# A change to a kernel

A Trainium2 kernel in raw Bass. Each change is traced through the code before it is run; then its result is given, and at the end why.

## The inputs

From the reference program:

~~~python
kernel_name = 'mk_flamingo_gated_d2_seqx_r4_7be636'
~~~

The reference program's inputs, by name, type and shape:

~~~text
x: float32 [16, 112, 256]
ctx_1024: float32 [16, 375, 256]
mask_BxS2_ik0: int32 [16, 375]
g_xattn: float32 [2]
g_ffn: float32 [2]
L0_xattn_ln_t_g: float32 [256]
L0_xattn_ln_t_b: float32 [256]
L0_xattn_ln_a_g: float32 [256]
L0_xattn_ln_a_b: float32 [256]
L0_xattn_Wq: float32 [256, 256]
L0_xattn_bq: float32 [256]
L0_xattn_Wk: float32 [256, 256]
L0_xattn_bk: float32 [256]
L0_xattn_Wv: float32 [256, 256]
L0_xattn_bv: float32 [256]
L0_xattn_ln_p_g: float32 [256]
L0_xattn_ln_p_b: float32 [256]
L0_ffn_router_DE: float32 [256, 8]
L0_ffn_w1_eDF: float32 [8, 256, 704]
L0_ffn_w3_eDF: float32 [8, 256, 704]
L0_ffn_w2_eFD: float32 [8, 704, 256]
L0_ffn_ws1_DF: float32 [256, 704]
L0_ffn_ws3_DF: float32 [256, 704]
L0_ffn_ws2_FD: float32 [704, 256]
L1_xattn_w1_w: float32 [256, 256]
L1_xattn_w1_b: float32 [256]
L1_xattn_w2_w: float32 [256, 512]
L1_xattn_w2_b: float32 [256]
L1_ffn_Wr: float32 [256, 8]
L1_ffn_rb: float32 [8]
L1_ffn_W1: float32 [8, 256, 512]
L1_ffn_W2: float32 [8, 512, 256]
L1_ffn_W3: float32 [8, 256, 512]
L1_ffn_Ws1: float32 [256, 512]
L1_ffn_Ws2: float32 [512, 256]
L1_ffn_Ws3: float32 [256, 512]
~~~

## The kernel

This version passes the check below. Parts that the changes do not touch are left out, as marked.

~~~python
from contextlib import ExitStack
import concourse.bass as bass
from concourse import mybir
F32 = mybir.dt.float32
I32 = mybir.dt.int32
ACT = mybir.ActivationFunctionType
ALU = mybir.AluOpType
AX_X = mybir.AxisListType.X
P = 128
NB, T, S, D = 16, 112, 375, 256
# ... lines 11 to 16 stand in the diff
BIG = 3.0e38
# ... lines 18 to 24 stand in the diff
        self.FC = -(-F // P)
# ... lines 26 to 30 left out
    def rows(self, c):
        return min(P, self.F - c * P)
LAYERS = (Layer(0, 704, 1), Layer(1, 512, 2))
class Arena:
    def __init__(self, *parts):
        self.parts = [[t, a, b] for t, a, b in parts]
    def take(self, *shape):
        n = 1
        for s in shape:
            n *= s
        for part in self.parts:
            t, a, b = part
            if a + n <= b:
                part[1] = a + n
                v = t[:, a:a + n]
                if len(shape) == 2:
                    v = v.rearrange("p (a b) -> p a b", a=shape[0])
                if len(shape) == 3:
                    v = v.rearrange("p (a b c) -> p a b c", a=shape[0], b=shape[1])
                if len(shape) == 4:
                    v = v.rearrange("p (a b c d) -> p a b c d", a=shape[0], b=shape[1], c=shape[2])
                return v
        raise ValueError("arena is full")
class Count:
    def __init__(self, sem, start=0):
        self.sem, self.start = sem, start
    def at(self, value):
        return value + self.start if self.start else value
class Steps:
    def __init__(self, count):
        self.sem, self.n, self.base = count.sem if count else None, 0, 0
# ... lines 62 to 66 left out
def due(value):
    return not isinstance(value, int) or value > 0
def upto(value, most):
    return min(value, most) if isinstance(value, int) else value
def has(b, n=NB):
    return not isinstance(b, int) or 0 <= b < n
def tile_of(t, b):
    return t[0:T, bass.ds(b, 1), :].rearrange("p a d -> p (a d)")
def flamingo(nc, x, ctx, mask, g_xattn, g_ffn, ln_t_g, ln_t_b, ln_a_g, ln_a_b, Wq, bq, Wk, bk, Wv, bv, ln_p_g,
# ... lines 76 to 79 left out
    router_w = (router0, router1)
    stack = ExitStack()
    with stack:
        def sb(name, cols, dt=F32):
            return stack.enter_context(nc.sbuf_tensor(name, [P, cols], dt))
        def sem(name):
            return stack.enter_context(nc.semaphore(name))
        xg = [nc.dram_tensor(f"dispatched{l.n}", [l.tiles * P, ROW], F32, kind="Internal").ap() for l in LAYERS]
        yg = [nc.dram_tensor(f"returned{l.n}", [NB * T * l.K + l.tiles * P, D], F32, kind="Internal").ap()
              for l in LAYERS]
        mask_rows = nc.dram_tensor("mask_rows", [NB, S], F32, kind="Internal").ap()
        xn_rows = [nc.dram_tensor(f"xn_rows{l.n}", [NB, T, D], F32, kind="Internal").ap() for l in LAYERS]
        WCOLS = LAYERS[0].F * 4 * E + LAYERS[0].FC * D * E
        W = sb("expert_weights", WCOLS)
        xs_t = sb("x_stream", NB * D)
        xnT_t = sb("xn_turned", KD * NB * T)
        R = sb("work", 7936)
# ... lines 97 to 99 left out
        ps = stack.enter_context(nc.psum_tensor("ps", [P, 8, 512], F32))
        xs = xs_t[:, :].rearrange("p (b d) -> p b d", b=NB)
# ... lines 102 to 109 left out
        used1 = E * 4 * l1.F + E * l1.FC * D
        spare = (((W, (E - 1) * 4 * l0.F, E * 4 * l0.F), (W, WCOLS - l0.FC * D, WCOLS)), ((W, used1, WCOLS),))
        f = Arena((fixed, 0, 800))
        ident = f.take(P)
        ones = f.take(P)
        before = f.take(T)
        gt_c, bt_c, ga_c, ba_c = f.take(KD), f.take(KD), f.take(KD), f.take(KD)
        bq_c, bk_c, b1_c = f.take(KD), f.take(KD), f.take(KD)
        wqbk, qbias, c0 = f.take(KD), f.take(KD), f.take(1)
        bqbk = f.take(KD)
        gates_raw, tanh_g = f.take(4), f.take(4)
        route_w = [f.take(KD, E), f.take(KD, E)]
        rb_bc = f.take(E)
# ... lines 123 to 135 left out
        def both_layers(name, l, total):
            if name not in kept:
                kept[name] = sem(name)
            return Count(kept[name], total * l.n)
        def one_layer(kind, name, l):
            return Count(sem(f"{kind}{l.n}_{name}"))
# ... lines 142 to 145 left out
        A, B = [], []
# ... lines 147 to 153 stand in the diff
                a.y = ar.take(2, D)
            a.kT = ar.take(2, KD, S)
            if l.n == 0:
                ar = Arena(*spare[0])
                a.mask_add = ar.take(2, S)
            a.probs = ar.take(S)
            a.pT = ar.take(SJ, T)
            a.crossT = ar.take(KD, T)
            a.tT = ar.take(KD, T)
# ... lines 163 to 169 stand in the diff
                a.Aqk, a.Wv, a.gp, a.bp, a.vbias = k.take(KD, D), k.take(KD, D), k.take(D), k.take(D), k.take(D)
                tmp = Arena((xnT_t, 0, KD * NB * T))
                a.Wq_r, a.Wk_r, a.WqT, a.WkT = (tmp.take(KD, D) for _ in range(4))
                a.bvec = tmp.take(KD, P)
# ... lines 174 to 221 left out
            a.xnT_ready = both_layers("a_xnT_ready", l, NB)
# ... lines 223 to 232 stand in the diff
            m = Ffn()
            if l.n == 0:
                m.midT_s = Arena((R, 0, 3072)).take(l.FC, GN)
                m.ws_gu = Arena((R, 3072, 6144)).take(2, KD, l.F)
# ... lines 237 to 248 stand in the diff
            m.tot, m.rank = sar.take(NB, E), sar.take(NB, E)
# ... lines 250 to 318 left out
            m.yscat3 = both_layers("f_yscat3", l, 16 * len(range(3, l0.tiles, 4)))
# ... lines 320 to 326 stand in the diff
        zeros_ready = sem("zeros_ready")
        init_dve = sem("init_dve")
        bias_own = sem("bias_own")
        dve_last = sem("dve_last")
        def load_expert(eng, l, e4, s):
            g_w, u_w, b_w = expert_w[l.n]
            gu = W[:, 0:E * 4 * l.F].rearrange("p (q f) -> p q f", f=l.F)
            q = l.FC * D // 4
            back = W[:, E * 4 * l.F:E * (4 * l.F + l.FC * D)]
            for m_, w in ((0, g_w), (1, u_w)):
                src = w.rearrange("e d f -> (e d) f")[bass.ds(e4 * (D // 4), D), :].rearrange("(k p) f -> p k f", p=P)
                eng.dma_start(gu[:, bass.ds(e4 + 2 * m_, 2)], src).then_inc(s.sem, 16)
            full = l.F // P
            rows = b_w.rearrange("e f d -> (e f) d")
            eng.dma_start(back[:, bass.ds(e4 * q, full * D)].rearrange("p (c d) -> p c d", d=D),
                          rows[bass.ds(e4 * (l.F // 4), full * P), :].rearrange("(c p) d -> p c d", p=P)
                          ).then_inc(s.sem, 16)
            if full < l.FC:
                r = l.rows(full)
                eng.dma_start(back[0:r, bass.ds(e4 * q + full * D, D)], rows[bass.ds(e4 * (l.F // 4) + full * P, r), :]
                              ).then_inc(s.sem, 16)
        DMAS = [3 + (l.F % P > 0) for l in LAYERS]
        def attention_left(eng, l):
            a = A[l.n]
            eng.wait_ge(a.final_read.sem, a.final_read.at(NB))
            eng.wait_ge(a.logits_ready.sem, a.logits_ready.at(NB))
            eng.wait_ge(a.xnT_ready.sem, a.xnT_ready.at(NB))
            if l.n == 0:
                eng.wait_ge(a.x_done.sem, a.x_done.at(NB))
# ... lines 356 to 374 stand in the diff
                body(i, i % 4)
            with eng.Fori(4, l.loop_hi - 3, 4) as r:
                for u in range(4):
                    body(r + u, u)
            for i in range(l.loop_hi, l.tiles + 1):
                body(i, i % 4)
        def load_shared(eng, l):
            a, m = A[l.n], B[l.n]
            g_w, u_w, b_w = shared_w[l.n]
            if l.n == 0:
                eng.wait_ge(a.normed.sem, a.normed.at(NB))
            for k_, w in ((0, g_w), (1, u_w)):
                eng.dma_start(m.ws_gu[:, k_], w.rearrange("(k p) f -> p k f", p=P)).then_inc(m.shared_in.sem, 16)
            if l.n == 0:
                eng.wait_ge(a.scores_done.sem, a.scores_done.at(NB))
            full = l.F // P
            eng.dma_start(m.ws_back[:, 0:full], b_w[0:full * P].rearrange("(c p) d -> p c d", p=P)
# ... lines 392 to 433 stand in the diff
                a = A[l.n]
                if due(b - 1):
# ... lines 436 to 456 stand in the diff
                attention_left(sp, l)
                rows_in, scat = (m.rows_in0, m.rows_in1), (m.scat0, m.scat1)
                def rows(g, h):
                    if due(g - 1):
                        sp.wait_ge(scat[h].sem, scat[h].at(64 * (g // 2) if isinstance(g, int) else 32 * (g - h)))
                    for u in range(4):
                        j = g * (4 // l.K) + u // l.K
                        src = xn_rows[l.n][bass.ds(j, 1)].rearrange("a t d -> t (a d)")
                        sp.dma_start(m.rows[0:T, 4 * h + u, 0:D], src).then_inc(rows_in[h].sem, 16)
# ... lines 466 to 508 left out
            def store(j, u):
                sp.wait_ge(m.fin_ready.sem, m.fin_ready.at(j + 1))
                sp.dma_start(out[bass.ds(j, 1)].rearrange("a t d -> t (a d)"), tile_of(xs, j)).then_inc(m.out_done.sem, 16)
# ... lines 512 to 519 left out
            sp.wait_ge(m.out_done.sem, m.out_done.at(16 * NB))
# ... lines 521 to 559 stand in the diff
                    for h in range(2):
                        nc.scalar.copy(a.w2T[:, 2 * h:2 * h + 2], ps[:, 1 + h, :].rearrange("p (k d) -> p k d", k=KD)
                                       ).then_inc(a.setup_act.sem, 1)
            def attention(l):
                a = A[l.n]
                def body(i, u):
                    if isinstance(i, int):
                        for at, e in ((0, 0), (2, 4), (13, 3), (15, 7)):
                            if i == at and e < E - 1 + l.n:
                                load_expert(act, l, 4 * e, B[l.n].weights_in)
                    elif u == 1:
                        load_expert(act, l, i - 1, B[l.n].weights_in)
                    elif u == 3:
                        load_expert(act, l, i + 13, B[l.n].weights_in)
                    b = i + 2
                    if has(b):
                        act.wait_ge(a.turned.sem, a.turned.at(b + 1))
                        if due(b):
# ... lines 578 to 581 left out
                    if has(b):
                        act.wait_ge(a.xnturn_done.sem, a.xnturn_done.at(b + 1))
                        dst = xn_rows[l.n][bass.ds(b, 1)].rearrange("a t d -> t (a d)")
                        act.dma_start(dst, a.xn[0:T, v % 2]).then_inc((a.rows_out0, a.rows_out1)[v % 2].sem, 16)
# ... lines 586 to 594 left out
                    if has(b):
# ... lines 596 to 599 left out
                        raw = a.probs[0:T] if l.n == 0 else ps[0:T, 4, 0:S]
# ... lines 601 to 633 left out
                    if has(b):
                        act.wait_ge(a.q_done.sem, a.q_done.at(b + 1))
                        bias = qbias if l.n == 0 else b1_c
                        for k in range(KD):
                            ins = nc.scalar.activation(a.qT[:, v % 2, k], ps[:, 3, k * T:(k + 1) * T], ACT.Identity,
                                                       bias=bias[:, k:k + 1],
                                                       scale=ga_c[:, k:k + 1] if l.n == 0 else 1.0)
                        if l.n == 0:
# ... lines 642 to 648 stand in the diff
                nc.scalar.activation(token_w[0:T].rearrange("p b k -> p k b")[:, 0:l.K], m.lw[0:T, 0:l.K], ACT.Sigmoid
                                     ).then_inc(m.gate_ready.sem, 1)
            def shared(l, late=False):
                a, m = A[l.n], B[l.n]
# ... lines 653 to 674 left out
            def routed(l):
# ... lines 676 to 682 left out
                def body(i, u):
                    if has(i, l.tiles):
                        for h in range(l.halves):
                            act.wait_ge(m.rgate_done.sem, m.rgate_done.at(i * l.halves + h + 1))
                            if h == 0:
                                if due(i * l.halves):
                                    act.wait_ge(m.rmid_ready.sem, m.rmid_ready.at(i * l.halves))
                            nc.scalar.activation(m.silu[:, h * l.FH:(h + 1) * l.FH], ps[:, h, 0:l.FH], ACT.Silu
                                                 ).then_inc(m.rsilu_ready.sem, 1)
                    turn(i + 1, u + 1)
                    if has(i, l.tiles):
                        act.wait_ge(m.mturn_done.sem, m.mturn_done.at(i + 1))
                        if due(i):
                            act.wait_ge(m.rout_done.sem, m.rout_done.at(i))
                        nc.scalar.copy(m.midT[:, 0:C1], ps[:, 5, :].rearrange("p (c t) -> p c t", c=C1)
                                       ).then_inc(m.midT_a.sem, 1)
# ... lines 699 to 704 left out
            act.wait_ge(B[0].rout_done.sem, B[0].rout_done.at(LAYERS[0].tiles))
# ... lines 706 to 712 left out
        def _(pe):
# ... lines 714 to 720 stand in the diff
                        for r in range(KD):
                            for c in range(KD):
# ... lines 723 to 739 stand in the diff
                        for k in range(KD):
                            mm(ps[:, 3, dc:dc + 1], a.WkT[:, k, dc * P:(dc + 1) * P], bq_c[:, k:k + 1],
                               start=(k == 0), stop=(k == KD - 1))
                        for k in range(KD):
# ... lines 744 to 752 stand in the diff
                    for r in range(KD):
# ... lines 754 to 761 left out
                    ins.then_inc(a.setup_pe.sem, 1)
                    pe.wait_ge(a.setup_act.sem, a.setup_act.at(3))
            def attention(l):
                a = A[l.n]
                def body(i, u):
# ... lines 767 to 790 left out
                    if has(b):
                        pe.wait_ge(a.xt_ready.sem, a.xt_ready.at(b + 1))
# ... lines 793 to 801 stand in the diff
                        if due(b):
                            pe.wait_ge(a.kT_ready.sem, a.kT_ready.at(b))
# ... lines 804 to 810 stand in the diff
# ... lines 811 to 821 left out
                    if has(b):
                        pe.wait_ge(a.pT_ready.sem, a.pT_ready.at(b + 1))
                        if due(b):
# ... lines 825 to 831 stand in the diff
                    if due(upto(i + 2, NB)):
                        pe.wait_ge(a.q_ready.sem, a.q_ready.at(upto(i + 2, NB)))
                    if isinstance(i, int) and due(upto(b, NB)):
# ... lines 835 to 864 left out
                    if has(b):
# ... lines 866 to 868 left out
                        for j in range(SJ):
# ... lines 870 to 876 stand in the diff
                sel = m.both[0:T].rearrange("p b e -> p (b e)")
                mm(ps[0:T, 4, 0:NB * E], before[0:T], sel, start=True, stop=True)
                mm(ps[0:T, 5, 0:NB * E], ones[0:T, 0:T], sel, start=True, stop=True).then_inc(m.disp_pe.sem, 1)
# ... lines 880 to 930 left out
            def routed(l):
# ... lines 932 to 948 left out
                def body(i, u):
# ... lines 950 to 995 left out
        def _(dve):
            v_ = nc.vector
            v_.memset(mv, 1.0).then_inc(init_dve, 1)
# ... lines 999 to 1024 stand in the diff
                dve.wait_ge(a.setup_dve.sem, a.setup_dve.at(3))
            def attention(l):
                a = A[l.n]
                own, chain = Steps(a.dve_own), Steps(a.dve_chain)
                tanh_a = tanh_g[0:T, l.n:l.n + 1]
                lo = 4
                def body(i, u):
                    if l.n == 0 and isinstance(i, int):
# ... lines 1033 to 1039 stand in the diff
                    def newton(n):
                        if not roots:
                            return
                        dve.wait_ge(chain.sem, chain.total())
                        if n % 3 == 0:
                            v_.scalar_tensor_tensor(newt, guess, -0.5, guess, ALU.mult, ALU.mult
                                                    ).then_inc(chain.sem, chain.one())
                        elif n % 3 == 1:
                            v_.tensor_tensor(newt, newt, uvar, ALU.mult).then_inc(chain.sem, chain.one())
# ... lines 1049 to 1053 left out
                    if has(b):
# ... lines 1055 to 1057 left out
                        else:
                            mask_in = (a.mask_in0, a.mask_in1)[v % 2]
# ... lines 1060 to 1067 left out
                    if has(b) and l.n == 0:
                        dve.wait_ge(own.sem, own.total())
                        v_.scalar_tensor_tensor(smax[0:T], smax[0:T], cq[0:T, v:v + 1], cq[0:T, v:v + 1],
                                                ALU.add, ALU.subtract).then_inc(own.sem, own.one())
# ... lines 1072 to 1077 left out
                    if has(b) and l.n == 1:
                        y_in = (a.y_in0, a.y_in1)[v % 2]
                        dve.wait_ge(y_in.sem, y_in.at(16 * (b // 2 + 1) if isinstance(b, int)
                                                      else 8 * (b - v % 2) + 16))
# ... lines 1082 to 1090 stand in the diff
                        newton(3 + j)
                    if has(b):
# ... lines 1093 to 1095 left out
                        elif isinstance(b, int):
                            dve.wait_ge(x_in[b // 4], 16)
# ... lines 1098 to 1171 left out
                def final(b, v):
# ... lines 1173 to 1179 left out
                    else:
# ... lines 1181 to 1184 left out
                        v_.scalar_tensor_tensor(tile_of(xs, b), ps[0:T, 7, 0:D], rinv[0:T, v:v + 1],
                                                tile_of(xs, b), ALU.mult, ALU.add).then_inc(a.final_read.sem, 1)
                def tail(i, u):
                    b = i + 2
                    if l.n == 1 and has(b):
                        dve.wait_ge(a.xpart_done.sem, a.xpart_done.at(b + 1))
# ... lines 1191 to 1197 stand in the diff
                dve.wait_ge(m.iota_done.sem, m.iota_done.at(4))
# ... lines 1199 to 1247 left out
                src, dst = m.acc, m.acc2
# ... lines 1249 to 1325 left out
            def routed(l):
# ... lines 1327 to 1337 left out
                def body(i, u):
                    if has(i, l.tiles):
                        for h in range(l.halves):
                            dve.wait_ge(m.rsilu_ready.sem, m.rsilu_ready.at(i * l.halves + h + 1))
                            dve.wait_ge(m.rup_done.sem, m.rup_done.at(i * l.halves + h + 1))
                            if h == 0:
                                if due(i):
                                    dve.wait_ge(m.mturn_done.sem, m.mturn_done.at(i))
                            v_.tensor_tensor(m.mid[:, h * l.FH:(h + 1) * l.FH], m.silu[:, h * l.FH:(h + 1) * l.FH],
                                             ps[:, 2 + h, 0:l.FH], ALU.mult).then_inc(m.rmid_ready.sem, 1)
                    out(i - 1, u - 1)
                    if has(i, l.tiles) and l.FC > 4:
                        dve.wait_ge(m.mturn_done.sem, m.mturn_done.at(i + 1))
                        if due(i):
                            dve.wait_ge(m.rout_done.sem, m.rout_done.at(i))
                        v_.tensor_copy(m.midT[:, 4], ps[:, 6, 0:P])
# ... lines 1354 to 1359 stand in the diff
            routed(LAYERS[0])
# ... lines 1361 to 1367 left out
            v_.tensor_scalar(token_w[0:T], token_w[0:T], tanh_g[0:T, 3:4], None, ALU.mult).then_inc(own.sem, own.one())
            dve.wait_ge(own.sem, own.total())
            fin_in = (m.fin_in0, m.fin_in1, m.fin_in2, m.fin_in3)
            def add(j, u):
# ... lines 1372 to 1390 left out
        def _(pool):
            g_ = nc.gpsimd
            g_.memset(ident, 0.0).then_inc(ident_ready, 1)
            g_.memset(ones, 1.0).then_inc(ident_ready, 1)
            pool.wait_ge(ident_ready, 2)
            g_.affine_select(out=ident, in_=ident, compare_op=ALU.not_equal, fill=1.0, base=0, pattern=[[-1, P]],
# ... lines 1397 to 1402 stand in the diff
                g_.iota(pad_rows[l.n], pattern=[[P, l.tiles]], base=NB * T * l.K, channel_multiplier=1
                        ).then_inc(pads_ready, 1)
                pool.wait_ge(pads_ready, l.n + 1)
            def zero_rows(l, zeros, lo, hi):
                rows = xg[l.n].rearrange("(j p) c -> p j c", p=P)
                pool.dma_start(rows[:, lo:hi, 0:D], zeros.unsqueeze(1).to_broadcast([P, hi - lo, D])
                               ).then_inc(dispatch_zeroed[l.n], 16)
                pool.dma_start(rows[:, lo:hi, D:ROW].bitcast(I32), pad_rows[l.n][:, lo:hi].unsqueeze(2),
                               allow_slow_non_contiguous=True).then_inc(dispatch_zeroed[l.n], 16)
            def attention(l):
                a = A[l.n]
                def body(i, u):
                    if l.n == 0 and isinstance(i, int) and i in (1, 2, 3):
                        part = l.tiles // 3
                        zero_rows(l, zero, (i - 1) * part, i * part)
                    b, v = i - 4, u
                    if has(b):
                        pool.wait_ge(a.rstd_ready.sem, a.rstd_ready.at(i + 4))
                        g_.tensor_tensor(a.xn[0:T, v % 2], tile_of(xs, b),
                                         mv[0:T, (u - 1) % 2, 4, 0:1].to_broadcast([T, D]), ALU.subtract
                                         ).then_inc(a.xn_centred.sem, 1)
                        pool.wait_ge(a.xn_centred.sem, a.xn_centred.at(b + 1))
                        g_.tensor_tensor(a.xn[0:T, v % 2], a.xn[0:T, v % 2],
                                         rstd[0:T, (u - 1) % 2, 4:5].to_broadcast([T, D]), ALU.mult
                                         ).then_inc(a.xn_ready.sem, 1)
                    b = i + 3
                    if has(b):
                        offset = a.bp if l.n == 0 else a.b2
                        if l.n == 0 and isinstance(b, int) and b == 0:
                            pool.wait_ge(a.setup_dve.sem, a.setup_dve.at(2))
                        pool.wait_ge(a.xt_ready.sem, a.xt_ready.at(b + 1))
                        g_.tensor_tensor(tile_of(xs, b), tile_of(xs, b), offset[0:T], ALU.add
                                         ).then_inc(a.xb_ready.sem, 1)
                    b, v = i - 5, (u - 5) % 4
                    if has(b):
                        if l.n == 0 and isinstance(b, int) and b == 13:
                            pool.wait_ge(dispatch_zeroed[0], 96)
                        pool.wait_ge(a.xnTb_ready.sem, a.xnTb_ready.at(b + 1))
                        g_.tensor_copy(xnT[:, :, bass.ds(b * T, T)], a.xnTb[:, v % 2]).then_inc(a.xnT_ready.sem, 1)
                        pool.wait_ge(a.xnT_ready.sem, a.xnT_ready.at(b + 1))
# ... lines 1443 to 1449 stand in the diff
                    r = l.rows(c)
# ... lines 1451 to 1454 left out
            def dispatch(l):
# ... lines 1456 to 1469 left out
                def four(g, h):
                    pool.wait_ge(rows_in[h].sem, rows_in[h].at(64 * (g // 2 + 1) if isinstance(g, int)
                                                               else 32 * (g - h) + 64))
                    rows = m.rows[0:T, 4 * h:4 * h + 4]
# ... lines 1474 to 1494 left out
                per = own.n
# ... lines 1496 to 1500 left out
            def routed(l):
                m = B[l.n]
                yscat = (m.yscat0, m.yscat1, m.yscat2, m.yscat3)
                def body(i, u):
                    if has(i, l.tiles):
                        pool.wait_ge(m.y_ready.sem, m.y_ready.at(i + 1))
                        pool.nop(nofuse=True)
                        g_.indirect_dma_start(out=yg[l.n][:, :],
                                              out_offset=bass.IndirectOffsetOnAxis(
                                                  ap=m.g[:, u, D:ROW].bitcast(I32), axis=0),
                                              in_=m.yo[:, u % 2], in_offset=None).then_inc(yscat[u].sem, 16)
# ... lines 1512 to 1554 left out
~~~

## The check

Each version is built for the chip and then run in the instruction-level simulator with its race detector on. The run must end, and the outputs must be finite and agree with the reference within bounds. A version can fail by a data race, a semaphore race, a deadlock, NaN or inf, wrong values, a read of memory that it has not written, or a refusal by the build. The simulator fills memory that was never written with NaN and refuses most reads of bytes that still belong to an earlier tile.

## Change 1, to the kernel above

~~~diff
--- before.py
+++ after.py
@@ -11,6 +11,8 @@
 KD = D // P
 SJ = 3
 SR = S // SJ
+SPLIT = 112
+KV1 = 8
 E = 8
 SCALE = D ** -0.5
 EPS = 1e-5
@@ -18,7 +20,7 @@
 ROW = D + 1
 GT = 4
 GN = GT * T
-FIRST, LOOPED, LAST = -4, 8, NB + 5
+FIRST, LAST = -4, NB + 5
 class Layer:
     def __init__(self, n, F, K):
         self.n, self.F, self.K = n, F, K
@@ -147,7 +149,8 @@
         for l in LAYERS:
             a = Attn()
             ar = Arena((R, 0, 7936), *spare[l.n])
-            a.kv = ar.take(4, SJ, D)
+            a.kv_ring = 4 if l.n == 0 else KV1
+            a.kv = ar.take(a.kv_ring, SJ, D)
             if l.n == 0:
                 a.raw = ar.take(4, SJ, D)
             else:
@@ -163,7 +166,8 @@
             a.qT = ar.take(2, KD, T)
             a.xnTb = ar.take(2, KD, T)
             a.xt = ar.take(2, D)
-            a.cross = ar.take(2, D)
+            if l.n == 0:
+                a.cross = ar.take(2, D)
             a.xn = ar.take(2, D)
             k = Arena((KT, 0, 1792))
             if l.n == 0:
@@ -223,10 +227,7 @@
             a.rstd_ready = both_layers("a_rstd_ready", l, NB + 7)
             a.mask_in0 = both_layers("a_mask_in0", l, 8 * NB)
             a.mask_in1 = both_layers("a_mask_in1", l, 8 * NB)
-            a.raw_in0 = both_layers("a_raw_in0", l, 4 * NB)
-            a.raw_in1 = both_layers("a_raw_in1", l, 4 * NB)
-            a.raw_in2 = both_layers("a_raw_in2", l, 4 * NB)
-            a.raw_in3 = both_layers("a_raw_in3", l, 4 * NB)
+            a.raw_in = [one_layer("a", f"raw_in{u}", l) for u in range(4 if l.n == 0 else KV1)]
             a.rows_out0 = both_layers("a_rows_out0", l, 16 * NB // 2)
             a.rows_out1 = both_layers("a_rows_out1", l, 16 * NB // 2)
             A.append(a)
@@ -237,12 +238,12 @@
                 m.ws_back = Arena((R, 6144, 7936)).take(l.FC, D)
                 m.silu_s = Arena((KT, 0, 1024)).take(2, GN)
             else:
-                far = Arena((W, used1 + 1024, WCOLS))
+                far = Arena((W, used1 + 4096, WCOLS))
                 m.ws_gu = far.take(2, KD, l.F)
                 m.ws_back = far.take(l.FC, D)
                 m.midT_s = far.take(l.FC, GN)
                 m.silu_s = far.take(2, GN)
-                m.fin = far.take(4, 2, D)
+                m.fin = R[:, 1024:3072].rearrange("p (a b c) -> p a b c", a=4, b=2)
             sar = Arena(*spare[0]) if l.n == 0 else Arena((R, 0, 7936))
             m.rows = sar.take(8, ROW)
             m.sel, m.eq, m.oh0, m.oh1, m.both, m.acc, m.acc2 = (sar.take(NB, E) for _ in range(7))
@@ -320,7 +321,9 @@
             B.append(m)
         ident_ready = sem("ident_ready")
         x_in = [sem(f"x_in{i}") for i in range(4)]
+        vectors_in = sem("vectors_in")
         small_in = sem("small_in")
+        wv_in = sem("wv_in")
         tanh_ready = sem("tanh_ready")
         pads_ready = sem("pads_ready")
         dispatch_zeroed = [sem(f"dispatch_zeroed{l.n}") for l in LAYERS]
@@ -356,19 +359,8 @@
             eng.wait_ge(a.xb_ready.sem, a.xb_ready.at(NB))
             for s in (a.rows_out0, a.rows_out1):
                 eng.wait_ge(s.sem, s.at(16 * NB // 2))
-        def loop(eng, body, lo, *steps):
-            for i in range(FIRST, lo):
-                body(i, i % 4)
-            before_loop = [c.n for c, per in steps]
-            with eng.Fori(lo, lo + LOOPED - 3, 4) as r:
-                for c, per in steps:
-                    c.base = (r - lo) * per
-                for u in range(4):
-                    body(r + u, (lo + u) % 4)
-            for (c, per), n in zip(steps, before_loop):
-                assert c.n == n + 4 * per, (c.n - n, per)
-                c.base, c.n = 0, n + LOOPED * per
-            for i in range(lo + LOOPED, LAST):
+        def loop(body):
+            for i in range(FIRST, LAST):
                 body(i, i % 4)
         def run_tiles(eng, l, body, first):
             for i in range(first, 4):
@@ -392,42 +384,40 @@
                           ).then_inc(m.shared_in.sem, 16)
             if full < l.FC:
                 eng.dma_start(m.ws_back[0:l.rows(full), full], b_w[full * P:l.F]).then_inc(m.shared_in.sem, 16)
-        SMALL = 17
+        VECTORS, SMALL = 6, 11
         block = stack.enter_context(nc.Block())
         @block.sync
         def _(sp):
-            a = A[0]
-            sp.dma_start(xs[0:T, 0:4], x[0:4].rearrange("b t d -> t b d")).then_inc(x_in[0], 16)
+            a = a0 = A[0]
+            def x_load(n):
+                sp.dma_start(xs[0:T, 4 * n:4 * n + 4], x[4 * n:4 * n + 4].rearrange("b t d -> t b d")
+                             ).then_inc(x_in[n], 16)
             sp.dma_start(a.mask_i[0:NB], mask).then_inc(a.mask_all.sem, 16)
-            def ctx_load(l, b, u):
+            def ctx_load(l, b):
                 if not has(b):
                     return
                 a = A[l.n]
                 if l.n == 0:
                     if due(b - 3):
                         sp.wait_ge(a.normed.sem, a.normed.at(b - 3))
-                    sp.dma_start(a.raw[0:SR, u % 4], ctx_tile(b)).then_inc(
-                        (a.raw_in0, a.raw_in1, a.raw_in2, a.raw_in3)[u % 4].sem, 16)
+                    dst, landed = a.raw[:, b % 4], a.raw_in[b % 4]
                 else:
-                    if due(b - 3):
-                        sp.wait_ge(a.cross_done.sem, a.cross_done.at(b - 3))
-                    sp.dma_start(a.kv[0:SR, u % 4], ctx_tile(b)).then_inc(
-                        (a.raw_in0, a.raw_in1, a.raw_in2, a.raw_in3)[u % 4].sem, 16)
-            def ctx_tile(b):
-                return ctx[bass.ds(b, 1)].rearrange("a (j s) d -> s (a j) d", s=SR)
-            def mask_load(l, b, u):
-                if l.n == 1 or not has(b):
+                    if due(b + 1 - KV1):
+                        sp.wait_ge(a.cross_done.sem, a.cross_done.at(b + 1 - KV1))
+                    dst, landed = a.kv[:, b % KV1], a.raw_in[b % KV1]
+                rows = ctx[b].rearrange("(p j) d -> p (j d)", j=SJ)
+                flat = dst.rearrange("p j d -> p (j d)")
+                sp.dma_start(flat[0:SPLIT], rows[0:SPLIT]).then_inc(landed.sem, 16)
+                sp.dma_start(flat[SPLIT:SR], rows[SPLIT:SR]).then_inc(landed.sem, 16)
+            def mask_load(l, b):
+                if not has(b):
                     return
                 a = A[l.n]
-                if isinstance(b, int) and b == 0:
-                    sp.wait_ge(a.mask_sum.sem, a.mask_sum.at(1))
-                    sp.dma_start(mask_rows, a.mask_f[0:NB]).then_inc(a.mask_stored.sem, 16)
-                    sp.wait_ge(a.mask_stored.sem, a.mask_stored.at(16))
                 if due(b - 1):
                     sp.wait_ge(a.max_ready.sem, a.max_ready.at(b - 1))
                 row = mask_rows[bass.ds(b, 1), :].rearrange("a s -> (a s)")
                 mask_in = (a.mask_in0, a.mask_in1)
-                sp.dma_start(a.mask_add[0:T, u % 2], row.partition_broadcast(T)).then_inc(mask_in[u % 2].sem, 16)
+                sp.dma_start(a.mask_add[0:T, b % 2], row.partition_broadcast(T)).then_inc(mask_in[b % 2].sem, 16)
             def y_load(l, b, u):
                 if l.n == 0 or not has(b):
                     return
@@ -436,21 +426,34 @@
                     sp.wait_ge(a.x2_done.sem, a.x2_done.at(b - 1))
                 sp.dma_start(a.y[0:T, u % 2], yg[0][bass.ds(b * T, T), :]).then_inc((a.y_in0, a.y_in1)[u % 2].sem, 16)
             def attention(l):
-                def body(i, u):
-                    ctx_load(l, i + (4 if l.n == 0 else 1), u + (4 if l.n == 0 else 1))
-                    y_load(l, i + 4, u + 4)
-                    mask_load(l, i, u)
-                for i in range(-4, 4):
-                    body(i, i % 4)
-                    if l.n == 0 and i in (-2, 0, 2):
-                        n = i // 2 + 2
-                        sp.dma_start(xs[0:T, 4 * n:4 * n + 4], x[4 * n:4 * n + 4].rearrange("b t d -> t b d")
-                                     ).then_inc(x_in[n], 16)
-                with sp.Fori(4, 9, 4) as r:
-                    for u in range(4):
-                        body(r + u, u)
-                for i in range(12, NB):
-                    body(i, i % 4)
+                def body(i):
+                    if i == -4:
+                        for b in range(4):
+                            ctx_load(l, b)
+                    else:
+                        ctx_load(l, i + 7)
+                    y_load(l, i + 4, i % 4)
+                if l.n == 0:
+                    ctx_load(l, 0)
+                    x_load(0)
+                    ctx_load(l, 1)
+                    x_load(1)
+                    ctx_load(l, 2)
+                    sp.wait_ge(a0.mask_sum.sem, a0.mask_sum.at(1))
+                    sp.dma_start(mask_rows, a0.mask_f[0:NB]).then_inc(a0.mask_stored.sem, 16)
+                    sp.wait_ge(a0.mask_stored.sem, a0.mask_stored.at(16))
+                    mask_load(l, 0)
+                    mask_load(l, 1)
+                    ctx_load(l, 3)
+                    x_load(2)
+                    x_load(3)
+                    for i in range(-1, NB):
+                        ctx_load(l, i + 5)
+                        if i >= 0:
+                            mask_load(l, i + 2)
+                else:
+                    for i in range(-4, NB):
+                        body(i)
             def experts(l):
                 a, m = A[l.n], B[l.n]
                 load_shared(sp, l)
@@ -521,39 +524,33 @@
         @block.scalar
         def _(act):
             a0 = A[0]
-            def col(dst, v, s):
-                act.dma_start(dst, v.rearrange("(k p) -> p k", p=P), allow_slow_non_contiguous=True).then_inc(s, 16)
+            def col(dst, v):
+                act.dma_start(dst, v.rearrange("(k p) -> p k", p=P), allow_slow_non_contiguous=True
+                              ).then_inc(vectors_in, 16)
             act.dma_start(a0.Wq_r, Wq.rearrange("(k p) e -> p k e", p=P)).then_inc(a0.consts_in.sem, 16)
             act.dma_start(a0.Wk_r, Wk.rearrange("(k p) e -> p k e", p=P)).then_inc(a0.consts_in.sem, 16)
-            act.dma_start(a0.Wv, Wv.rearrange("(k p) e -> p k e", p=P)).then_inc(a0.consts_in.sem, 16)
-            for dst, v in ((gt_c, ln_t_g), (bt_c, ln_t_b), (ga_c, ln_a_g), (ba_c, ln_a_b), (bq_c, bq), (bk_c, bk),
-                           (b1_c, w1_b)):
-                col(dst, v, small_in)
-            for n in range(2):
-                act.dma_start(gates_raw[:, n:n + 1], g_xattn[n:n + 1].partition_broadcast(P)).then_inc(small_in, 16)
-                act.dma_start(gates_raw[:, 2 + n:3 + n], g_ffn[n:n + 1].partition_broadcast(P)).then_inc(small_in, 16)
-                act.dma_start(route_w[n], router_w[n].rearrange("(k p) e -> p k e", p=P)).then_inc(small_in, 16)
-            act.dma_start(rb_bc, rb.partition_broadcast(P)).then_inc(small_in, 16)
-            act.dma_start(a0.gp, ln_p_g.partition_broadcast(P)).then_inc(small_in, 16)
-            act.dma_start(a0.bp, ln_p_b.partition_broadcast(P)).then_inc(small_in, 16)
-            act.dma_start(a0.vbias, bv.partition_broadcast(P)).then_inc(small_in, 16)
+            for dst, v in ((bt_c, ln_t_b), (ba_c, ln_a_b), (bq_c, bq), (bk_c, bk), (gt_c, ln_t_g), (ga_c, ln_a_g)):
+                col(dst, v)
             def setup(l):
                 a = A[l.n]
                 if l.n == 0:
                     act.wait_ge(a.setup_pe.sem, a.setup_pe.at(1))
                     nc.scalar.copy(a.WqT, ps[:, 0, :].rearrange("p (k d) -> p k d", k=KD)).then_inc(a.setup_act.sem, 1)
                     nc.scalar.copy(a.WkT, ps[:, 1, :].rearrange("p (k d) -> p k d", k=KD)).then_inc(a.setup_act.sem, 1)
-                    act.wait_ge(small_in, 16 * SMALL)
-                    nc.scalar.activation(tanh_g, gates_raw, ACT.Tanh).then_inc(tanh_ready, 1)
+                    act.wait_ge(vectors_in, 16 * VECTORS)
                     act.wait_ge(a.setup_pe.sem, a.setup_pe.at(3))
                     for k in range(KD):
                         nc.scalar.activation(a.Aqk[:, k], ps[:, 2, k * D:(k + 1) * D], ACT.Identity,
                                              scale=gt_c[:, k:k + 1])
+                    act.wait_ge(a.setup_pe.sem, a.setup_pe.at(4))
+                    for k in range(KD):
                         nc.scalar.activation(wqbk[:, k:k + 1], ps[:, 3, 2 + k:3 + k], ACT.Identity,
                                              scale=gt_c[:, k:k + 1])
                         nc.scalar.activation(qbias[:, k:k + 1], ps[:, 3, k:k + 1], ACT.Identity,
                                              scale=ga_c[:, k:k + 1])
                     nc.scalar.copy(c0[0:T], ps[0:T, 3, 4:5]).then_inc(a.setup_act.sem, 1)
+                    act.wait_ge(small_in, 16 * SMALL)
+                    nc.scalar.activation(tanh_g, gates_raw, ACT.Tanh).then_inc(tanh_ready, 1)
                 else:
                     act.wait_ge(a.setup_pe.sem, a.setup_pe.at(1))
                     nc.scalar.copy(a.w1T, ps[:, 0, :].rearrange("p (k d) -> p k d", k=KD)).then_inc(a.setup_act.sem, 1)
@@ -642,7 +639,7 @@
                             ins = nc.scalar.activation(cq[0:T, v:v + 1], ps[0:T, 3, 256:257], ACT.Identity,
                                                        bias=c0[0:T])
                         ins.then_inc(a.q_ready.sem, 1)
-                loop(act, body, 5)
+                loop(body)
             def gates(l):
                 m = B[l.n]
                 act.wait_ge(m.lk_ready.sem, m.lk_ready.at(1))
@@ -714,7 +711,7 @@
             mm = nc.tensor.matmul
             def setup(l):
                 a = A[l.n]
-                pe.wait_ge(a.consts_in.sem, a.consts_in.at(16 * (3 if l.n == 0 else 2)))
+                pe.wait_ge(a.consts_in.sem, a.consts_in.at(32))
                 if l.n == 0:
                     pe.wait_ge(ident_ready, 4)
                     for n, w in ((0, a.Wq_r), (1, a.Wk_r)):
@@ -723,17 +720,18 @@
                                 ins = nc.tensor.transpose(ps[:, n, c * D + r * P:c * D + (r + 1) * P],
                                                           w[:, r, c * P:(c + 1) * P], ident)
                     ins.then_inc(a.setup_pe.sem, 1)
+                    pe.wait_ge(vectors_in, 16 * VECTORS)
+                    for n, w, offset in ((0, a.Wq_r, bt_c), (1, a.Wk_r, ba_c)):
+                        for c in range(KD):
+                            for k in range(KD):
+                                ins = mm(ps[:, 4, 2 * n + c:1 + 2 * n + c], w[:, k, c * P:(c + 1) * P],
+                                         offset[:, k:k + 1], start=(k == 0), stop=(k == KD - 1))
+                    ins.then_inc(a.setup_pe.sem, 1)
                     pe.wait_ge(a.setup_act.sem, a.setup_act.at(2))
                     for dc in range(KD):
                         for k in range(KD):
-                            mm(ps[:, 2, dc * D:(dc + 1) * D], a.WqT[:, k, dc * P:(dc + 1) * P], a.WkT[:, k],
-                               start=(k == 0), stop=(k == KD - 1))
-                    pe.wait_ge(small_in, 16 * SMALL)
-                    for n, w, offset in ((0, a.Wq_r, bt_c), (1, a.Wk_r, ba_c)):
-                        for c in range(KD):
-                            for k in range(KD):
-                                ins = mm(ps[:, 3, 8 + 2 * n + c:9 + 2 * n + c], w[:, k, c * P:(c + 1) * P],
-                                         offset[:, k:k + 1], start=(k == 0), stop=(k == KD - 1))
+                            ins = mm(ps[:, 2, dc * D:(dc + 1) * D], a.WqT[:, k, dc * P:(dc + 1) * P], a.WkT[:, k],
+                                     start=(k == 0), stop=(k == KD - 1))
                     ins.then_inc(a.setup_pe.sem, 1)
                     pe.wait_ge(a.setup_dve.sem, a.setup_dve.at(1))
                     for dc in range(KD):
@@ -744,9 +742,11 @@
                             mm(ps[:, 3, 2 + dc:3 + dc], a.WqT[:, k, dc * P:(dc + 1) * P], bk_c[:, k:k + 1],
                                start=(k == 0), stop=(k == KD - 1))
                     for k in range(KD):
-                        mm(ps[0:T, 3, 4:5], ones[:, 0:T], bqbk[:, k:k + 1], start=(k == 0), stop=(k == KD - 1))
+                        ins = mm(ps[0:T, 3, 4:5], ones[:, 0:T], bqbk[:, k:k + 1], start=(k == 0), stop=(k == KD - 1))
+                    ins.then_inc(a.setup_pe.sem, 1)
+                    pe.wait_ge(wv_in, 16)
                     for k in range(KD):
-                        ins = mm(ps[0:T, 4, 0:D], a.bvec[:, k, 0:T], a.Wv[:, k], start=(k == 0), stop=(k == KD - 1))
+                        ins = mm(ps[0:T, 5, 0:D], a.bvec[:, k, 0:T], a.Wv[:, k], start=(k == 0), stop=(k == KD - 1))
                     ins.then_inc(a.setup_pe.sem, 1)
                     pe.wait_ge(a.setup_act.sem, a.setup_act.at(3))
                 else:
@@ -793,9 +793,8 @@
                         if l.n == 0:
                             pe.wait_ge(a.normed.sem, a.normed.at(b + 1))
                         if l.n == 1:
-                            raw_in = (a.raw_in0, a.raw_in1, a.raw_in2, a.raw_in3)
-                            pe.wait_ge(raw_in[v].sem, raw_in[v].at(16 * (b // 4 + 1)
-                                                          if isinstance(b, int) else 4 * (b - v) + 16))
+                            landed = a.raw_in[b % KV1]
+                            pe.wait_ge(landed.sem, landed.at(32 * (b // KV1 + 1)))
                         for k in range(KD):
                             nc.tensor.transpose(ps[:, 2, k * T:(k + 1) * T], a.xt[0:T, v % 2, k * P:(k + 1) * P],
                                                 ident[0:T, 0:T])
@@ -804,7 +803,7 @@
                         for k in range(KD):
                             for j in range(SJ):
                                 ins = nc.tensor.transpose(ps[:, k, j * SR:(j + 1) * SR],
-                                                          a.kv[0:SR, v, j, k * P:(k + 1) * P], ident[0:SR, 0:SR])
+                                                          a.kv[0:SR, b % a.kv_ring, j, k * P:(k + 1) * P], ident[0:SR, 0:SR])
                         ins.then_inc(a.turned.sem, 1)
                     b = i - 2
                     if has(b):
@@ -825,7 +824,7 @@
                             pe.wait_ge(a.crossT_ready.sem, a.crossT_ready.at(b))
                         for k in range(KD):
                             for j in range(SJ):
-                                ins = mm(ps[:, 6, k * T:(k + 1) * T], a.kv[0:SR, v, j, k * P:(k + 1) * P],
+                                ins = mm(ps[:, 6, k * T:(k + 1) * T], a.kv[0:SR, b % a.kv_ring, j, k * P:(k + 1) * P],
                                          a.pT[0:SR, j], start=(j == 0), stop=(j == SJ - 1))
                         ins.then_inc(a.cross_done.sem, 1)
                     b = i - 5
@@ -870,7 +869,7 @@
                             ins = nc.tensor.transpose(ps[0:SR, 5, j * T:(j + 1) * T],
                                                       a.probs[0:T, j * SR:(j + 1) * SR], ident[0:T, 0:T])
                         ins.then_inc(a.pT_done.sem, 1)
-                loop(pe, body, 5)
+                loop(body)
             def ranks(l):
                 m = B[l.n]
                 pe.wait_ge(m.disp_sel.sem, m.disp_sel.at(1))
@@ -999,26 +998,28 @@
             v_.memset(uvar, 1.0).then_inc(init_dve, 1)
             def masks(a):
                 dve.wait_ge(a.mask_all.sem, a.mask_all.at(16))
-                v_.tensor_scalar(a.mask_f[0:NB], a.mask_i[0:NB], 0.0, -BIG, ALU.is_equal, ALU.mult
-                                 ).then_inc(a.mask_sum.sem, 1)
+                v_.tensor_scalar(a.mask_f[0:NB].rearrange("b (j p) -> b j p", j=SJ),
+                                 a.mask_i[0:NB].rearrange("b (p j) -> b j p", j=SJ),
+                                 0.0, -BIG, ALU.is_equal, ALU.mult).then_inc(a.mask_sum.sem, 1)
             def weights_before(a):
-                dve.wait_ge(small_in, 16 * SMALL)
+                dve.wait_ge(vectors_in, 16 * VECTORS)
                 dve.wait_ge(ident_ready, 4)
-                dve.wait_ge(tanh_ready, 1)
                 dve.wait_ge(a.setup_pe.sem, a.setup_pe.at(2))
-                v_.tensor_tensor(bq_c, bq_c, ps[:, 3, 8:10], ALU.add).then_inc(bias_own, 1)
-                v_.tensor_tensor(bk_c, bk_c, ps[:, 3, 10:12], ALU.add).then_inc(bias_own, 1)
+                v_.tensor_tensor(bq_c, bq_c, ps[:, 4, 0:2], ALU.add).then_inc(bias_own, 1)
+                v_.tensor_tensor(bk_c, bk_c, ps[:, 4, 2:4], ALU.add).then_inc(bias_own, 1)
                 dve.wait_ge(bias_own, 2)
                 v_.tensor_tensor(bqbk, bq_c, bk_c, ALU.mult)
                 for k in range(KD):
                     ins = v_.tensor_scalar(a.bvec[:, k], ones, ba_c[:, k:k + 1], None, ALU.mult)
                 ins.then_inc(a.setup_dve.sem, 1)
+            def weights_after(a):
+                dve.wait_ge(small_in, 16 * SMALL)
+                dve.wait_ge(tanh_ready, 1)
                 v_.tensor_scalar(a.gp, a.gp, tanh_g[:, 0:1], None, ALU.mult)
                 v_.tensor_scalar(a.bp, a.bp, tanh_g[:, 0:1], None, ALU.mult).then_inc(a.setup_dve.sem, 1)
-            def weights_after(a):
-                dve.wait_ge(a.consts_in.sem, a.consts_in.at(48))
-                dve.wait_ge(a.setup_pe.sem, a.setup_pe.at(3))
-                v_.tensor_tensor(a.vbias[0:T], a.vbias[0:T], ps[0:T, 4, 0:D], ALU.add)
+                dve.wait_ge(wv_in, 16)
+                dve.wait_ge(a.setup_pe.sem, a.setup_pe.at(5))
+                v_.tensor_tensor(a.vbias[0:T], a.vbias[0:T], ps[0:T, 5, 0:D], ALU.add)
                 for k in range(KD):
                     ins = v_.tensor_scalar(a.Wv[:, k], a.Wv[:, k], ga_c[:, k:k + 1], None, ALU.mult)
                 ins.then_inc(a.setup_dve.sem, 1)
@@ -1033,7 +1034,6 @@
                         if i == -3:
                             weights_before(a)
                         if i == -2:
-                            masks(a)
                             weights_after(a)
                     roots = not isinstance(i, int) or FIRST < i <= NB + 3
                     w, w1 = u % 2, (u - 1) % 2
@@ -1082,9 +1082,8 @@
                         v_.scalar_tensor_tensor(tile_of(xs, b), a.y[0:T, v % 2], tanh_g[0:T, 2:3],
                                                 tile_of(xs, b), ALU.mult, ALU.add).then_inc(a.x2_done.sem, 1)
                     if has(b) and l.n == 0:
-                        raw_in = (a.raw_in0, a.raw_in1, a.raw_in2, a.raw_in3)[v]
-                        dve.wait_ge(raw_in.sem, raw_in.at(16 * (b // 4 + 1) if isinstance(b, int)
-                                                          else 4 * (b - v) + 16))
+                        landed = a.raw_in[b % 4]
+                        dve.wait_ge(landed.sem, landed.at(32 * (b // 4 + 1)))
                     for j in range(SJ):
                         if has(b) and l.n == 0:
                             v_.bn_stats(bn[0:SR, j], a.raw[0:SR, v, j]).then_inc(own.sem, own.one())
@@ -1191,7 +1190,7 @@
                         dve.wait_ge(a.xb_ready.sem, a.xb_ready.at(b + 1))
                         v_.scalar_tensor_tensor(tile_of(xs, b), ps[0:T, 7, D:2 * D], tanh_a, tile_of(xs, b), ALU.mult,
                                                 ALU.add).then_inc(a.xpart_read.sem, 1)
-                loop(dve, body, lo, (own, (18, 8)[l.n]), (chain, 10))
+                loop(body)
             def dispatch(l):
                 a, m = A[l.n], B[l.n]
                 own = Steps(m.own_dve)
@@ -1354,6 +1353,7 @@
                         r = l.rows(5)
                         v_.tensor_copy(m.midT[0:r, 5], ps[0:r, 6, P:2 * P]).then_inc(m.midT_d.sem, 1)
                 run_tiles(dve, l, body, 0)
+            masks(A[0])
             attention(LAYERS[0])
             dispatch(LAYERS[0])
             shared(LAYERS[0])
@@ -1397,6 +1397,19 @@
                              channel_multiplier=1).then_inc(ident_ready, 1)
             g_.affine_select(out=before, in_=ones[:, 0:T], compare_op=ALU.is_gt, fill=0.0, base=0, pattern=[[1, T]],
                              channel_multiplier=-1).then_inc(ident_ready, 1)
+            a = A[0]
+            pool.dma_start(a.Wv, Wv.rearrange("(k p) e -> p k e", p=P)).then_inc(wv_in, 16)
+            for n in range(2):
+                pool.dma_start(gates_raw[:, n:n + 1], g_xattn[n:n + 1].partition_broadcast(P)).then_inc(small_in, 16)
+                pool.dma_start(gates_raw[:, 2 + n:3 + n], g_ffn[n:n + 1].partition_broadcast(P)).then_inc(small_in, 16)
+            pool.dma_start(a.gp, ln_p_g.partition_broadcast(P)).then_inc(small_in, 16)
+            pool.dma_start(a.bp, ln_p_b.partition_broadcast(P)).then_inc(small_in, 16)
+            pool.dma_start(a.vbias, bv.partition_broadcast(P)).then_inc(small_in, 16)
+            for n in range(2):
+                pool.dma_start(route_w[n], router_w[n].rearrange("(k p) e -> p k e", p=P)).then_inc(small_in, 16)
+            pool.dma_start(rb_bc, rb.partition_broadcast(P)).then_inc(small_in, 16)
+            pool.dma_start(b1_c, w1_b.rearrange("(k p) -> p k", p=P), allow_slow_non_contiguous=True
+                           ).then_inc(small_in, 16)
             g_.memset(zero, 0.0).then_inc(zeros_ready, 1)
             pool.wait_ge(zeros_ready, 1)
             for l in LAYERS:
@@ -1443,7 +1456,7 @@
                         rows_out = (a.rows_out0, a.rows_out1)[v % 2]
                         pool.wait_ge(rows_out.sem, rows_out.at(16 * (b // 2 + 1) if isinstance(b, int)
                                                                else 8 * (b - v % 2) + 16))
-                loop(pool, body, 5)
+                loop(body)
             def shared_middles(l, g, copied):
                 m = B[l.n]
                 for c in range(l.FC):
~~~

### Trace

1. Hunks in order.
   - Constants: SPLIT, KV1=8 added; LOOPED removed.
   - Attn: `a.kv` ring is 8 for layer 1; `a.cross` only in layer 0.
   - Semaphores: `raw_in` is a list per layer; `vectors_in` and `wv_in` are new.
   - Ffn layer 1: `far` starts at used1+4096; `m.fin` becomes R[1024:3072].
   - `loop(body)` is now plain Python, so every i is an int.
   - SP: ctx loads are split over partitions 0:112 and 112:125 with layout s=3p+j; mask, x and y loads are reordered.
   - ACT: the constant loads are divided and the tanh moves after c0. PE setup: banks 4 and 5, five increments. PE attention: slots use b % kv_ring.
   - DVE: mask permuted and moved first; gp/bp scaling moves to weights_after; ctx waits are 32 per tile.
   - Pool: issues Wv and eleven small loads.

2. Space, layer 1. R has 7936 columns: kv 6144, y 512 (6656). kT 1500 does not fit and goes to W. probs 375, pT 336, crossT 224 and tT 224 reach 7815. qT 448, xnTb 448, xt 512 and xn 512 go to W: 1500+448+448+512+512=3420, below 4096. used1=16384+8192=24576 and WCOLS=22528+12288=34816, so `far` has 6144 columns. It takes 2048+1024+1792+896=5760. Everything fits and is disjoint.

3. Context order. `ctx[b].rearrange("(p j) d -> p (j d)", j=SJ)` puts row 3p+j at [p, j], so kT column j*125+p is row 3p+j. The mask writes (j p) from (p j), the same permutation. These agree.

4. Context semaphores. Two DMAs give 32 per tile. Layer 0 tile 4 waits for normed 1, which follows the 32 wait on slot 0. Layer 1 tile 8 waits for cross_done 1, and PE waited for 32 on slot 0 before turning tile 0. Full counts are waited each time, so no other increment can stand in.

5. Setup counts. vectors_in: six `col` calls, VECTORS=6. small_in: 4 gates, gp, bp, vbias, 2 route_w, rb and b1 make 11=SMALL. setup_pe: transposes 1, offsets 2, Aqk 3, biases 4, Wv 5. ACT reads bank 2 after 3 and bank 3 after 4. DVE reads bank 4 after 2 and bank 5 after 5. PE writes bank 2 while DVE reads bank 4, so the banks differ; the Trainium skill's PSUM page has collisions only within one bank and quadrant. No cycle: bvec gives setup_dve 1, PE goes on to 4, ACT reaches c0 and tanh, and DVE then enters weights_after. The definitions of setup_pe and consts_in are left out.

6. SP, layer 0, start. `masks(A[0])` needs only mask_all, whose DMA is first on SP, so the wait on mask_sum is met. mask_load(0) and (1) have no wait, and x_load(2) and (3) follow. For i=0, ctx 5 waits for normed 2 and mask 2 waits for max_ready 1. Nothing printed makes this circular.

7. SP, layer 1. ctx_load(i+7) waits for cross_done(i), then y_load(i+4) follows. The former wait ahead of the same y tile was cross_done(i-2), so this is tighter. The batch offsets of the DVE and PE sections that decide whether it can circle are left out. The question stays open.

8. What else depended on i being a register? The old `loop` on ACT ran `Fori(5, 10, 4)`: r=5 and 9, bodies 5 to 12. ACT's attention body, which the diff does not touch, reads:
   `if isinstance(i, int): for at, e in ((0, 0), (2, 4), (13, 3), (15, 7))`
   `elif u == 1: load_expert(act, l, i - 1, ...)`
   `elif u == 3: load_expert(act, l, i + 13, ...)`
   In the old loop, i=5 gave e4=4 (expert 1), i=7 gave 20 (expert 5), i=9 gave 8 (expert 2), and i=11 gave 24 (expert 6). With 0, 4, 3 and 7 from the int branch, that made all eight.

9. New run by hand. FIRST=-4 to LAST=21, every i an int. At i=0 expert 0 loads, i=2 expert 4, i=5 is an int that matches no entry, i=7, 9 and 11 match none, i=13 loads expert 3, i=15 loads expert 7 (layer 1 only, since `e < E - 1 + l.n`). The `elif` arms are unreachable. Does the diff add these loads elsewhere? No added line calls `load_expert`. Experts 1, 2, 5 and 6 are never loaded, in either layer.

10. Count consequence. DMAS is [4, 3]. In layer 0, ACT's attention formerly raised `weights_in` by 7*4*16=448; now it raises it by 3*4*16=192, a shortfall of 256. Layer 1 formerly had 8*3*16=384 and now 4*3*16=192. The lines that wait on `weights_in` in routed are left out. However, `load_expert` increments that semaphore and DMAS exists to size such a wait. Any wait for the complete weights of layer 0 can never be met. PE would stop, with ACT, DVE and Pool waiting behind it. If no wait covered a missing expert, PE would in layer 0 read W columns that hold no expert weights and are unwritten.

11. Other int branches. Pool's `i in (1, 2, 3)` and `b == 13` and SP's straight loops behave the same unrolled. DVE's Steps have base 0 and count on directly. `m.fin` in R is loaded for the final adds from yg; its load waits are left out, and this comes after the failure.

12. Weighing. The missing expert loads are certain on every schedule and hit layer 0's routed stage first. The likely form is a wait on `weights_in` that is 256 short, hence a hang. A read of unwritten W comes second, and the tighter y wait in step 7 would also end as a hang. The forecast is a deadlock.

Verdict before the run: it deadlocks (chance of passing: 4 in 100).

### Result

The version deadlocked.

~~~text
DeadlockException: Deadlock detected!
simulate(): machine quiescent with 10 timeline(s) still parked — deadlock:
  The program has branches, so an instruction said to be still to come may never run.
  Core 0: PE is stuck at I-2819 (EventSemaphore, just before kernel.py:946): f0_weights_in (Sem143) is 192 and must be >= 448. Everything found on this core that adds to it has run; ACT I-937 (DMACopy, kernel.py:349) is the last in program order.
  Core 0: PL is stuck at I-9840 (EventSemaphore, just before kernel.py:1521): f_y_ready (Sem172) is 0 and must be >= 1. DVE I-7783 (TensorCopy, kernel.py:1336) would add 1, but comes 10 instructions after I-7767, where DVE is stuck; 19 more instructions would add to it.
  Core 0: ACT is stuck at I-1088 (TensorCopy, kernel.py:678): f_gturn_done (Sem167) is 0 and must be >= 1. PE I-2822 (Matmult, kernel.py:946) would add 1, but comes 3 instructions after I-2819, where PE is stuck; 19 more instructions would add to it.
  Core 0: DVE is stuck at I-7767 (EventSemaphore, just before kernel.py:1345): f_rsilu_ready (Sem175) is 0 and must be >= 1. ACT I-1090 (Activation, kernel.py:687) would add 1, but 
~~~

## Trying a fix

Steps 8 to 10 found this fault. The message ties to it: PE stands at f0_weights_in, 192 of 448, short by 256, which is four experts of four DMAs of 16. The repair has to issue experts 1, 5, 2 and 6 at i = 5, 7, 9 and 11 in the integer branch.

~~~diff
--- before.py
+++ after.py
@@ -562,5 +562,5 @@
                 def body(i, u):
                     if isinstance(i, int):
-                        for at, e in ((0, 0), (2, 4), (13, 3), (15, 7)):
+                        for at, e in ((0, 0), (2, 4), (5, 1), (7, 5), (9, 2), (11, 6), (13, 3), (15, 7)):
                             if i == at and e < E - 1 + l.n:
                                 load_expert(act, l, 4 * e, B[l.n].weights_in)
~~~

Layer 0 then issues seven experts, 7*4*16 = 448, and layer 1 eight, 8*3*16 = 384, each at its old iteration and into its old columns of W. Expert 7 of layer 0 still stays off the scratch. What remains is what the hang hid: the y load of layer 1 now behind cross_done(i), the final tiles in R, and waits in left-out lines. The order of the stages makes the y load likely sound, so a pass is favoured. Chance of passing: 77 in 100.

The patched version passed the check.

The run confirms that the four added entries restore the 448 increments. The patched version was not run on a chip. The patch cures the fault and gives up no part of the change. The two `elif` arms stay in as dead code and could go. The forecast's view that the y load is likely sound rested partly on left-out lines; the simulated run ends, but no run tested that hunk alone.

## Why change 1 failed

The rule that decides the case is that a wait ends only when the increments add up to its threshold; it comes from the code and the message. Before the change, the register loop took i = 5 to 12 through the `elif` arms, which issued the loads that the int branch lacks. On a chip the count would also stay at 192 and PE would hang.

The trace in hindsight. The forecast was right, and steps 8 to 10 decided it. Step 10 inferred the wait on `weights_in` from `load_expert` and `DMAS`, as the lines that wait are left out; the message shows it. Step 7 left the tighter `cross_done` wait ahead of the y load open, and step 12 named it a possible second hang. The patched version keeps those lines and finishes, so that wait does not block in the simulator. It also passes with the `m.fin` of step 11 in R. Neither says anything of a chip.

To carry over. When a register loop is unrolled into plain Python, go through each `isinstance(i, int)` branch in the bodies it calls, list what the register arms issued on each trip, and recount the semaphore totals that later waits expect.
